# A change to a kernel

A Trainium2 kernel in raw Bass. Each change is traced through the code before it is run; then its result is given, and at the end why.

## The inputs

The reference program's inputs, by name, type and shape:

~~~text
L0_attn_a_x: float32 [16, 256, 128]
L0_attn_a_Wq: float32 [128, 128]
L0_attn_a_Wk: float32 [128, 128]
L0_attn_a_Wv: float32 [128, 128]
L0_attn_a_lq1: float32 [4]
L0_attn_a_lq2: float32 [4]
L0_attn_a_lk1: float32 [4]
L0_attn_a_lk2: float32 [4]
L0_attn_a_Wo: float32 [128, 128]
L0_attn_a_bo: float32 [128]
L0_attn_a_ln1_g: float32 [128]
L0_attn_a_ln1_b: float32 [128]
L0_attn_a_ln2_g: float32 [128]
L0_attn_a_ln2_b: float32 [128]
L0_attn_a_W1: float32 [512, 128]
L0_attn_a_b1: float32 [512]
L0_attn_a_W2: float32 [128, 512]
L0_attn_a_b2: float32 [128]
L0_attn_b_time_mix_r: float32 [1, 1, 128]
L0_attn_b_time_mix_k: float32 [1, 1, 128]
L0_attn_b_time_mix_v: float32 [1, 1, 128]
L0_attn_b_W_r: float32 [128, 128]
L0_attn_b_W_k: float32 [128, 128]
L0_attn_b_W_v: float32 [128, 128]
L0_attn_b_W_o: float32 [128, 128]
L0_attn_b_time_decay: float32 [16, 8]
L0_attn_b_time_first: float32 [16, 8]
L0_attn_b_ln_gamma: float32 [128]
L0_attn_b_ln_beta: float32 [128]
L0_ffn_wqkv: float32 [2, 128, 1536]
L0_ffn_q_scale: float32 [2, 64]
L0_ffn_k_scale: float32 [2, 64]
L0_ffn_wo: float32 [2, 512, 128]
L0_ffn_ln_g: float32 [2, 128]
L0_ffn_ln_b: float32 [2, 128]
L0_ffn_w1: float32 [2, 128, 682]
L0_ffn_b1: float32 [2, 682]
L0_ffn_w2: float32 [2, 341, 128]
L0_ffn_b2: float32 [2, 128]
L1_attn_a_w_qkv: float32 [384, 128]
L1_attn_a_w_proj: float32 [128, 128]
L1_attn_a_b_proj: float32 [128]
L1_attn_b_Wq: float32 [16, 8, 128]
L1_attn_b_bq: float32 [16, 8]
L1_attn_b_Wk: float32 [16, 8, 128]
L1_attn_b_bk: float32 [16, 8]
L1_attn_b_Wv: float32 [16, 8, 128]
L1_attn_b_bv: float32 [16, 8]
L1_attn_b_Wo: float32 [128, 128]
L1_attn_b_bo: float32 [128]
L1_ffn_W1: float32 [8, 128, 512]
L1_ffn_W2: float32 [8, 512, 128]
L1_ffn_Wg: float32 [128, 8]
L1_ffn_bg: float32 [8]
L2_attn_a_wq: float32 [128, 128]
L2_attn_a_wk: float32 [128, 128]
L2_attn_a_wv: float32 [128, 128]
L2_attn_a_wo: float32 [128, 128]
L2_attn_a_lambda_q1: float32 [8]
L2_attn_a_lambda_k1: float32 [8]
L2_attn_a_lambda_q2: float32 [8]
L2_attn_a_lambda_k2: float32 [8]
L2_attn_a_g: float32 [16]
L2_attn_b_Wq: float32 [128, 128]
L2_attn_b_Wk: float32 [128, 32]
L2_attn_b_Wv: float32 [128, 32]
L2_attn_b_Wo: float32 [128, 128]
L2_ffn_W_fc: float32 [512, 128]
L2_ffn_ln_w: float32 [512]
L2_ffn_ln_b: float32 [512]
L2_ffn_W_proj: float32 [128, 512]
L3_attn_a_norm_w: float32 [128]
L3_attn_a_conv_w: float32 [128, 1, 3]
L3_attn_a_conv_b: float32 [128]
L3_attn_a_a: float32 [128]
L3_attn_a_b: float32 [128]
L3_attn_a_mlp_norm_w: float32 [128]
L3_attn_a_w_gate: float32 [128, 512]
L3_attn_a_b_gate: float32 [512]
L3_attn_a_w_up: float32 [128, 512]
L3_attn_a_b_up: float32 [512]
L3_attn_a_w_down: float32 [512, 128]
L3_attn_a_b_down: float32 [128]
L3_attn_b_Wq: float32 [128, 128]
L3_attn_b_Wk: float32 [128, 128]
L3_attn_b_Wv: float32 [256, 128]
L3_attn_b_Wg: float32 [256, 128]
L3_attn_b_Wo: float32 [128, 256]
L3_attn_b_gnorm_w: float32 [64]
L3_ffn_W_fc: float32 [512, 128]
L3_ffn_ln_w: float32 [512]
L3_ffn_ln_b: float32 [512]
L3_ffn_W_proj: float32 [128, 512]
~~~

## The kernel

This version passes the check below. Parts that the changes do not touch are left out, as marked.

~~~python
from contextlib import ExitStack
import concourse.bass as bass
from concourse import mybir
F32 = mybir.dt.float32
BF16 = mybir.dt.bfloat16
ALU = mybir.AluOpType
ACT = mybir.ActivationFunctionType
AX = mybir.AxisListType.X
P = 128
SEQ, DM = 256, 128
TT = SEQ // P
SLOTS = 2
BANK = 512
# ... lines 14 to 31 left out
    def up(self):
        self.raised += 1
        return self.sem, 1
    def next(self, eng, k=1):
        n = self.seen.get(id(eng), 0) + k
        self.seen[id(eng)] = n
        g, multiples = ROUND[id(eng)]
        if self.per_round not in multiples:
            multiples[self.per_round] = g * self.per_round
        return self.sem, multiples[self.per_round] + n
LAYERS = range(16)
LAG = 15
def host_arrays(i):
# ... lines 45 to 49 left out
    def put(name, a):
        out[name] = np.ascontiguousarray(a)
    def column(v):
        return np.reshape(v, (-1, 1))
    def chunks(w):
        return np.reshape(w, (-1, P, w.shape[-1])).transpose(1, 0, 2)
    def chunk_columns(v):
        return np.reshape(v, (-1, P)).T
    def replicated(v):
        return np.broadcast_to(np.reshape(v, (1, -1)), (P, np.size(v)))
    order = np.arange(128).reshape(16, 4, 2).transpose(2, 0, 1).reshape(-1)
    put("L0a_wqkv", np.concatenate([i["L0_attn_a_Wq"].T[:, order], i["L0_attn_a_Wk"].T[:, order],
                                    i["L0_attn_a_Wv"].T], 1))
    put("L0a_lam", np.concatenate([replicated(i["L0_attn_a_" + n]) for n in ("lq1", "lk1", "lq2", "lk2")], 1))
    put("L0a_wo", i["L0_attn_a_Wo"].T)
    put("L0a_cols", np.concatenate([column(i["L0_attn_a_" + n]) for n in ("ln1_g", "ln1_b", "ln2_g", "ln2_b")]
                                   + [chunk_columns(i["L0_attn_a_b1"])], 1))
    put("L0a_w1", i["L0_attn_a_W1"].T)
    put("L0a_w2", chunks(i["L0_attn_a_W2"].T))
    hid = i["L0_ffn_w2"].shape[1]
    for l in range(2):
# ... lines 71 to 73 left out
        w2 = np.zeros((3 * P, DM), f32)
        w2[:hid] = i["L0_ffn_w2"][l]
        put(f"L0f_w2{l}", chunks(w2))
        b = np.zeros((2, 3 * P), f32)
        b[:, :hid] = i["L0_ffn_b1"][l].reshape(2, hid)
        put(f"L0f_cols{l}", np.concatenate([column(i["L0_ffn_ln_g"][l]), column(i["L0_ffn_ln_b"][l]),
                                            chunk_columns(b[0]), chunk_columns(b[1])], 1))
        put(f"L0f_scale{l}", np.concatenate([replicated(i["L0_ffn_q_scale"][l]), replicated(i["L0_ffn_k_scale"][l])], 1))
    half = np.arange(0, 64, 2, dtype=f32)
    inv = (1.0 / 10000.0 ** (half / 64)).astype(f32)
    t = np.arange(SEQ, dtype=f32)
    fr = t[:, None] * inv[None, :]
    base = ((half + 0.4 * 64) / (1.4 * 64)).astype(f32)
    sc = base[None, :] ** ((t - SEQ // 2) / 32.0)[:, None]
    cos, sin = np.cos(fr), np.sin(fr)
    tab = np.stack([np.concatenate([cos * sc, cos * sc], 1), np.concatenate([-sin * sc, sin * sc], 1),
                    np.concatenate([cos / sc, cos / sc], 1), np.concatenate([-sin / sc, sin / sc], 1)], 1)
    put("L0f_rot", tab.reshape(TT, P, 4, 64).transpose(1, 0, 2, 3).astype(f32))
    q = np.arange(SEQ)
    far = -1e30
    band = np.where((q[None, :] <= q[:, None]) & (q[:, None] <= q[None, :] + 64), 0.0, far)
    put("band_qk", np.concatenate([band[0:128, 0:128], band[128:256, 64:256]], 1).astype(bf16))
    put("band_kq", np.concatenate([band.T[0:128, 0:192], band.T[128:256, 128:256]], 1).astype(bf16))
    caus = np.where(q[None, :128] <= q[:128, None], 0.0, far)
    put("caus", np.concatenate([caus, caus.T], 1).astype(bf16))
    put("ident", np.eye(P, dtype=f32))
    put("identb", np.eye(P).astype(bf16))
    sel, sel3 = np.zeros((P, 8, P), f32), np.zeros((P, 8, P), f32)
    for h in range(8):
        sel[h, h] = 1.0
        sel3[h:24:8, h] = 1.0
    put("sel", sel)
    put("sel3", sel3.astype(bf16))
    put("L0b_w", np.concatenate([i["L0_attn_b_W_" + n].T for n in "rkvo"], 1))
# ... lines 108 to 126 stand in the diff
    put("ones_rows", ones_rows)
    w = i["L1_attn_a_w_qkv"].T
    att("L1a", w[:, 0:128], w[:, 128:256], w[:, 256:384], i["L1_attn_a_w_proj"].T)
    flat = lambda n: np.reshape(i["L1_attn_b_" + n], (128, 128)).T
    att("L1b", flat("Wq"), flat("Wk"), flat("Wv"), i["L1_attn_b_Wo"].T, i["L1_attn_b_bq"], i["L1_attn_b_bk"])
    att("L2a", i["L2_attn_a_wq"], i["L2_attn_a_wk"], i["L2_attn_a_wv"], i["L2_attn_a_wo"])
    put("L2a_lam", np.concatenate([replicated(i["L2_attn_a_lambda_" + n]) for n in ("q1", "k1", "q2", "k2")], 1))
    put("L2a_g", column(np.tile(i["L2_attn_a_g"], 8)))
# ... lines 135 to 147 stand in the diff
    put("L1f_rank", np.broadcast_to(8.0 - np.arange(8, dtype=f32), (P, 8)))
    for l in ("L2", "L3"):
        put(l + "f_w1", i[l + "_ffn_W_fc"].T)
        put(l + "f_w2", chunks(i[l + "_ffn_W_proj"].T))
        put(l + "f_cols", np.concatenate([chunk_columns(i[l + "_ffn_ln_w"]), chunk_columns(i[l + "_ffn_ln_b"])], 1))
    put("L3a_cols", np.concatenate([column(i["L3_attn_a_norm_w"]), np.reshape(i["L3_attn_a_conv_w"], (128, 3)),
                                    column(i["L3_attn_a_conv_b"]), column(i["L3_attn_a_a"]), column(i["L3_attn_a_b"]),
                                    column(i["L3_attn_a_mlp_norm_w"]), chunk_columns(i["L3_attn_a_b_gate"]),
                                    chunk_columns(i["L3_attn_a_b_up"])], 1))
    put("L3a_wg", i["L3_attn_a_w_gate"])
    put("L3a_wu", i["L3_attn_a_w_up"])
    put("L3a_wd", chunks(i["L3_attn_a_w_down"]))
    turn = np.arange(128).reshape(4, 2, 16)[:, ::-1].reshape(-1)
    wq, wk = i["L3_attn_b_Wq"].T, i["L3_attn_b_Wk"].T
    put("L3b_wqk", np.concatenate([wq, wq[:, turn], wk, wk[:, turn]], 1))
    put("L3b_wv", i["L3_attn_b_Wv"].T)
    put("L3b_wg", i["L3_attn_b_Wg"].T)
    put("L3b_wo", chunks(i["L3_attn_b_Wo"].T))
    put("L3b_gn", column(np.tile(i["L3_attn_b_gnorm_w"], 2)))
    inv = (1.0 / f32(10000.0) ** (np.arange(0, 32, 2, dtype=f32) / 32)).astype(f32)
    fr = (t[:, None] * inv[None, :]).T
    c, s = np.cos(fr), np.sin(fr)
    put("L3b_rot", np.stack([np.tile(np.concatenate([c, c]), (4, 1)), np.tile(np.concatenate([-s, s]), (4, 1))], 1).astype(f32))
    gam = 1.0 - np.exp2(-5.0 - np.arange(4.0))
    diff = q[None, :] - q[:, None]
    dec = np.stack([np.where(diff >= 0, g ** np.maximum(diff, 0), 0.0) * 32 ** -0.5 for g in gam], 1)
    put("L3b_dec", np.concatenate([dec[0:128], dec[128:256, :, 128:256]], 2).astype(f32))
    rows = [i["L0_attn_a_bo"], i["L0_attn_a_b2"], i["L0_ffn_b2"][0], i["L0_ffn_b2"][1], i["L1_attn_a_b_proj"],
            np.reshape(i["L1_attn_b_bv"], (128,)), i["L1_attn_b_bo"], i["L3_attn_a_b_down"]]
    put("rows", np.concatenate([np.stack(rows), np.zeros((P - len(rows), DM), f32)]))
    put("L1f_bg", np.concatenate([i["L1_ffn_bg"].reshape(1, 8), np.zeros((P - 1, 8), f32)]))
    return out
def build(nc, x, out, ins, totals, layers, groups):
    with ExitStack() as ctx:
        S = range(SLOTS)
        def sbuf(name, shape, dtype=F32):
            return ctx.enter_context(nc.sbuf_tensor(name, shape, dtype))
        w = {name: sbuf(name, list(a.shape), a.dtype) for name, a in ins.items() if name not in STAGED}
        psum = [ctx.enter_context(nc.psum_tensor(f"psum{s}", [P, 4 * BANK], F32)) for s in S]
        arena = [sbuf(f"arena{s}", [P, ARENA]) for s in S]
        at = 0
        for name in STAGED:
            shape = ins[name].shape
            flat = arena[0][:, at:at + product(shape[1:])]
            at += flat.shape[1]
# ... lines 193 to 218 left out
        def sig(name, s=0):
            if (name, s) not in signals:
                signals[name, s] = Signal(ctx.enter_context(nc.semaphore(f"{name}{s}")), totals.get((name, s), 1))
            return signals[name, s]
# ... lines 223 to 231 left out
        def bank(s, b, n=BANK, at=0):
            return psum[s][:, b * BANK + at:b * BANK + at + n]
        def carve(s, *sizes):
            parts, at = [], 0
            for n in sizes:
                parts.append(arena[s][:, at:at + n])
                at += n
            assert at <= ARENA, at
            return parts
# ... lines 241 to 275 left out
        def turn_tensor(pe, step, src, b=0, n=TT, waits="tok_ready", raises="turned"):
            for s in (yield step):
                pe.wait_ge(*sig(waits, s).next(pe))
                for i in range(n):
                    last = pe.transpose(psum[s][:, b * BANK + i * P:b * BANK + (i + 1) * P], src(s, i), w["ident"][:])
                last.then_inc(*sig(raises, s).up())
        def feat_scalar(act, step, dst=None, n=SEQ, scale=1.0, bias=0.0, b=0, raises="feat_ready"):
            for s in (yield step):
                act.wait_ge(*sig("turned", s).next(act))
                d = feat[s][:, 1:1 + SEQ] if dst is None else dst(s)
                act.activation(d, psum[s][:, b * BANK:b * BANK + n], ACT.Identity, scale=scale, bias=bias)\
                   .then_inc(*sig(raises, s).up())
        def out_tensor(pe, step, lhs, rhs, bias=None, b=0, waits="feat_ready"):
            for s in (yield step):
                pe.wait_ge(*sig(waits, s).next(pe))
                for t in range(TT):
                    o = bank(s, b, DM, t * DM)
                    for c, r in enumerate(rhs):
                        last = pe.matmul(o, lhs(s, c, t), r, start=c == 0, stop=bias is None and c == len(rhs) - 1)
                    if bias is not None:
                        last = pe.matmul(o, *bias, start=False, stop=True)
# ... lines 297 to 311 left out
        def L0a_vector(dve):
# ... lines 313 to 316 left out
            for t in range(TT):
# ... lines 318 to 354 left out
                for s in (yield 22 + 18 * t):
# ... lines 356 to 359 left out
                    sq = sc[:, 0:128]
                    dve_done(dve, dve.tensor_tensor(sq, o, o, ALU.mult))
                    dve_done(dve, dve.tensor_reduce(mx[:, 0:16], sq.rearrange("p (a d) -> p a d", d=8), AX, ALU.add))
# ... lines 363 to 410 left out
        def L0a_scalar(act):
            cols = w["L0a_cols"]
            yield from feat_scalar(act, 6, scale=cols[:, 0:1], bias=cols[:, 1:2])
            for s in (yield 8):
                qkv = L0a_buf(s)[0].rearrange("p (t n) -> p t n", t=TT)
                act.wait_ge(*sig("proj_ready", s).next(act))
                ps = psum[s][:, BANK:3 * BANK].rearrange("p (t n) -> p t n", t=TT)
                act.activation(qkv[:, :, 0:128], ps[:, :, 0:128], ACT.Identity, scale=0.5)
                act.activation(qkv[:, :, 128:384], ps[:, :, 128:384], ACT.Identity).then_inc(*sig("qkv_ready", s).up())
# ... lines 420 to 425 left out
            yield from feat_scalar(act, 51, scale=cols[:, 2:3], bias=cols[:, 3:4])
            for s in (yield 53):
                hid = carve(s, 1024)[0]
                act.wait_ge(*sig("hidden_ready", s).next(act))
                for c in range(4):
                    last = act.activation(hid[:, c * SEQ:(c + 1) * SEQ], psum[s][:, c * SEQ:(c + 1) * SEQ], ACT.Relu,
                                          bias=cols[:, 4 + c:5 + c])
                last.then_inc(*sig("hid_used", s).up())
        def hidden_tensor(pe, step, weights, n=4, b=0):
            for s in (yield step):
                pe.wait_ge(*sig("feat_ready", s).next(pe))
                for c in range(n):
                    last = pe.matmul(psum[s][:, b * BANK + c * SEQ:b * BANK + (c + 1) * SEQ], weights[:, c * P:(c + 1) * P],
                                     feat[s][:, 1:1 + SEQ], start=True, stop=True)
                last.then_inc(*sig("hidden_ready", s).up())
        def L0a_tensor(pe):
            yield from turn_tensor(pe, 5, lambda s, i: tok[s][:, i, :])
            for s in (yield 7):
# ... lines 444 to 446 left out
                last.then_inc(*sig("proj_ready", s).up())
            yield from turn_tensor(pe, 46, lambda s, i: tok[s][:, i, :])
            yield from out_tensor(pe, 47, feat_tile, [w["L0a_wo"][:]], row("L0a_bo"), b=1)
            yield from turn_tensor(pe, 51, lambda s, i: tok[s][:, i, :])
            yield from hidden_tensor(pe, 52, w["L0a_w1"][:])
            yield from out_tensor(pe, 54, lambda s, c, t: carve(s, 1024)[0][:, c * SEQ + t * P:c * SEQ + (t + 1) * P],
                       [w["L0a_w2"][:, c, :] for c in range(4)], row("L0a_b2"), b=2, waits="hid_used")
        VS = 240
        def att_buf(s):
            qs, ks, v, ring, rc = carve(s, 1024, 1024, 2 * VS, 8 * BANK, 32)
            return qs.bitcast(BF16), ks.bitcast(BF16), v, ring, rc
        def att_split(s):
            ring = att_buf(s)[3]
            return ring[:, 0:512], ring[:, 512:1024], ring[:, 1024:1792].bitcast(BF16)
        def split_max(dve, s, half, dst):
            src, rest = (maxima[s][:, at + 16 * half:at + 16 * half + 16].rearrange("p (t n) -> p t n", t=TT)
                         for at in (0, 32))
            dve_done(dve, dve.tensor_copy(dst(0), src))
            dve_done(dve, dve.tensor_tensor(rest, src, dst(0), ALU.subtract))
# ... lines 466 to 472 stand in the diff
                + [(37, "weigh", 3), (38, "gather", 0), (39, "back", 0), (40, "divide", 0)]
        ATT_STEPS = att_steps()
        def att_probs(s, pair):
            return att_buf(s)[3][:, (pair % 4) * 2 * BANK:(pair % 4 + 1) * 2 * BANK].rearrange("p (h x) -> p h x", h=2)
        def att_out(s):
# ... lines 478 to 483 stand in the diff
            for s in (yield 5):
                x, rest, parts = att_split(s)
                act.wait_ge(*sig("q_ready", s).next(act))
                if a.rope:
                    act.wait_ge(*sig("rotated", s).next(act))
                    act.activation(parts[:, 0:512], x, ACT.Identity).then_inc(*sig("part_ready", s).up())
                else:
                    for c in range(2):
                        last = act.activation(parts[:, c * SEQ:(c + 1) * SEQ], bank(s, 0, SEQ, c * SEQ), ACT.Identity,
                                              bias=cols[:, c:c + 1])
                    last.then_inc(*sig("part_ready", s).up())
            for s in (yield 5):
                act.wait_ge(*sig("ones_set", s).next(act))
                act.wait_ge(*sig("v_ready", s).next(act))
                act.activation(a.values(s), bank(s, 1, TT * a.nv * a.dv).rearrange("p (t h d) -> p t h d", t=TT, h=a.nv),
                               ACT.Identity).then_inc(*sig("v_copied", s).up())
            for s in (yield 6):
                x, rest, parts = att_split(s)
                act.wait_ge(*sig("shifted_ready", s).next(act))
# ... lines 503 to 518 stand in the diff
                            act.wait_ge(*sig("pv_done", s).next(act))
                        p, src = att_probs(s, n), psum[s][:, 0:2 * BANK].rearrange("p (h x) -> p h x", h=2)
                        if a.causal:
                            p, src = p[:, :, 0:SEQ + P], src[:, :, 0:SEQ + P]
                        act.activation(p, src, ACT.Exp, scale=a.scale).then_inc(*sig("exp_done", s).up())
                    elif stage == "gather":
                        act.wait_ge(*sig("heads_done", s).next(act))
                        act.activation(att_out(s)[:, BANK:2 * BANK], bank(s, 3), ACT.Identity)\
                           .then_inc(*sig("heads_copied", s).up())
            yield from feat_scalar(act, 42, scale=a.out_scale)
        def att_gpsimd(pool, a):
            yield from rstd_gpsimd(pool, 1, 1e-5)
            for s in (yield 1):
                pool.memset(att_buf(s)[2], 1.0).then_inc(*sig("ones_set", s).up())
            if a.diff:
                yield from rstd_gpsimd(pool, 40, 1e-5, n=16)
        def att_tensor(pe, a):
            yield from enter_tensor(pe)
            f = lambda s: feat[s][:, 1:1 + SEQ]
            for s in (yield 3):
                pe.wait_ge(*sig("feat_ready", s).next(pe))
                for c in range(2):
                    last = pe.matmul(bank(s, 0, SEQ, c * SEQ), w[a.name + "_wqk"][:, c * P:(c + 1) * P], f(s), start=True, stop=True)
                if a.rope:
                    for c in range(2):
                        last = pe.matmul(bank(s, 2, SEQ, c * SEQ), w[a.name + "_wqk2"][:, c * P:(c + 1) * P], f(s),
                                         start=True, stop=True)
                last.then_inc(*sig("q_ready", s).up())
                n = a.nv * a.dv
                for t in range(TT):
                    last = pe.matmul(bank(s, 1, n, t * n), feat_tile(s, 0, t), w[a.name + "_wv"][:], start=True,
                                     stop=a.bv is None)
# ... lines 551 to 575 stand in the diff
                    pe.wait_ge(*sig("q_shifted", s).next(pe))
                qs, ks = att_buf(s)[0:2]
                o = [bank(s, first + hh).rearrange("p (i k) -> p i k", i=2) for hh in range(2)]
                if a.causal:
                    for hh in range(2):
                        pe.matmul(o[hh][:, :, qt * P:(qt + 1) * P], w["identb"][:],
                                  w["caus"][:, 0:P].unsqueeze(1).to_broadcast([P, 2, P]), start=True, stop=False,
                                  skip_group_check=True)
                for i in range(2 * hq, 2 * hq + 2):
                    for hh in range(2):
                        r = slice(64 * hh, 64 * hh + 64)
                        last = pe.matmul(o[hh][:, i % 2, 0:keys], qs[r, i * SEQ + qt * P:i * SEQ + (qt + 1) * P],
                                         ks[r, i * SEQ:i * SEQ + keys], start=not a.causal, stop=True,
                                         skip_group_check=a.causal)
                last.then_inc(*sig("s_ready", s).up())
            def turn_maxima(s, half):
                if half == 0:
                    pe.wait_ge(*sig("max_taken", s).next(pe))
                pe.wait_ge(*sig("max_split", s).next(pe))
                for i in range(4 * half, 4 * half + 4):
                    for qt in range(TT):
                        last = pe.matmul(psum[s][:, i * SEQ + qt * P:i * SEQ + (qt + 1) * P],
                                         negmax[s][:, qt, i * P:(i + 1) * P], w["identb"][:], start=True, stop=True)
                last.then_inc(*sig("maxT_ready", s).up())
            def weigh(s, g):
# ... lines 601 to 604 left out
                v = att_buf(s)[2]
                for kt in range(TT):
                    q0 = P if a.causal and kt == 1 else 0
                    for r in range(4):
                        va = kt * VS + (4 * g + r) // a.share * (a.dv + 1)
                        last = pe.matmul(psum[s][32 * r:32 * r + 32, 2 * BANK + g * SEQ + q0:2 * BANK + (g + 1) * SEQ],
# ... lines 611 to 614 left out
            def unit(s, pair):
# ... lines 616 to 619 left out
                qs, ks = att_buf(s)[0:2]
                if a.causal:
                    for hh in range(2):
                        pe.matmul(bank(s, hh).rearrange("p (kt q) -> p kt q", kt=2)[:, :, 0:P], w["identb"][:],
                                  w["caus"][:, P:2 * P].unsqueeze(1).to_broadcast([P, 2, P]), start=True, stop=False,
                                  skip_group_check=True)
                for kt in range(TT):
                    q0 = P if a.causal and kt == 1 else 0
                    for hh in range(2):
                        r = slice(64 * hh, 64 * hh + 64)
                        last = pe.matmul(bank(s, hh, SEQ - q0, kt * SEQ), ks[r, pair * SEQ + kt * P:pair * SEQ + (kt + 1) * P],
                                         qs[r, pair * SEQ + q0:(pair + 1) * SEQ], start=not a.causal, stop=True,
                                         skip_group_check=a.causal)
                last.then_inc(*sig("st_ready", s).up())
                if pair >= 2 and pair % 2 == 0:
                    weigh(s, pair // 2 - 1)
            def back(s):
                pe.wait_ge(*sig("heads_copied", s).next(pe, 2))
                for g in range(4):
                    for qt in range(TT):
                        last = pe.transpose(bank(s, qt, P, g * P), att_out(s)[:, g * SEQ + qt * P:g * SEQ + (qt + 1) * P],
                                            w["ident"][:])
                last.then_inc(*sig("o_ready", s).up())
# ... lines 643 to 649 stand in the diff
                        turn_maxima(s, n)
                    elif stage == "unit":
                        unit(s, n)
                    elif stage == "weigh":
                        weigh(s, n)
                    elif stage == "back":
                        back(s)
            yield from turn_tensor(pe, 42, lambda s, i: tok[s][:, i, :])
            yield from out_tensor(pe, 43, feat_tile, [w[a.name + "_wo"][:]], None if a.bo is None else row(a.bo), b=1)
        def att_vector(dve, a):
            yield from enter_vector(dve)
            cols = w[a.name + "_cols"]
            if a.rope:
                for s in (yield 4):
                    x, rest, parts = att_split(s)
                    dve.wait_ge(*sig("q_ready", s).next(dve))
                    dve.tensor_tensor(x, bank(s, 0), w["L2b_rot"][:, 0:512], ALU.mult)
                    dve_done(dve, dve.tensor_tensor(rest, bank(s, 2), w["L2b_rot"][:, 512:1024], ALU.mult))
                    done(dve, "rotated", dve.tensor_tensor(x, x, rest, ALU.add), s)
            else:
                for s in (yield 4):
                    dve.wait_ge(*sig("q_ready", s).next(dve))
            for s in (yield 6):
                x, rest, parts = att_split(s)
                dve.wait_ge(*sig("part_ready", s).next(dve))
                if a.rope:
                    dve.tensor_tensor(rest, x, parts[:, 0:512], ALU.subtract).then_inc(*sig("shifted_ready", s).up())
                else:
                    for c in range(2):
                        last = dve.scalar_tensor_tensor(rest[:, c * SEQ:(c + 1) * SEQ], bank(s, 0, SEQ, c * SEQ), cols[:, c:c + 1],
                                                        parts[:, c * SEQ:(c + 1) * SEQ], ALU.add, ALU.subtract)
                    last.then_inc(*sig("shifted_ready", s).up())
            for s in (yield 7):
# ... lines 683 to 697 stand in the diff
                keys = P if a.causal and qt == 0 else SEQ
                at = 16 * (hq // 2) + 8 * qt + 4 * (hq % 2)
                dve.wait_ge(*sig("s_ready", s).next(dve))
                dve.tensor_reduce(maxima[s][:, at:at + 4].rearrange("p (i h) -> p h i", h=2),
                                  psum[s][:, first * BANK:(first + 2) * BANK].rearrange("p (h i k) -> p h i k", h=2, i=2)
                                  [:, :, :, 0:keys], AX, ALU.max, negate=True).then_inc(*sig("max_taken", s).up())
            def place_maxima(s, half):
                dve.wait_ge(*sig("max_taken", s).next(dve, 4))
                n5 = negmax[s][:].rearrange("p t (h r) -> p t h r", r=64)[:, :, 8 * half:8 * half + 8]
                split_max(dve, s, half, lambda part: n5[:, :, :, 48 + part]).then_inc(*sig("max_split", s).up())
            def shift_queries(s, half):
                q = att_buf(s)[0][:, half * 1024:(half + 1) * 1024]
                dve.wait_ge(*sig("maxT_ready", s).next(dve))
                dve.tensor_tensor(q, q, psum[s][:, half * 1024:(half + 1) * 1024], ALU.add)\
                   .then_inc(*sig("q_shifted", s).up())
            def divide(s):
                qs, ks, v, ring, rc = att_buf(s)
                dve.wait_ge(*sig("o_ready", s).next(dve))
                o = psum[s][:, 0:2 * BANK].rearrange("p (t h d) -> p t h d", t=TT, h=16)
# ... lines 717 to 726 left out
                both = ring[:, 0:512].rearrange("p (t h d) -> p t h d", t=TT, h=16)
                for t in range(TT):
                    last = dve.tensor_tensor(both[:, t], o[:, t, :, 0:16],
                                             r[:, t, :].unsqueeze(2).to_broadcast([P, 16, 16]), ALU.mult)
                dve_done(dve, last)
                both = ring[:, 0:512].rearrange("p (x two d) -> p x two d", two=2, d=16)
                df, sq = ring[:, 1024:1280], ring[:, 1280:1536]
                dve_done(dve, dve.tensor_tensor(df.rearrange("p (x d) -> p x d", d=16), both[:, :, 0], both[:, :, 1], ALU.subtract))
                dve_done(dve, dve.tensor_tensor(sq, df, df, ALU.mult))
                dve_done(dve, dve.tensor_reduce(rc[:, 0:16], sq.rearrange("p (x d) -> p x d", d=16), AX, ALU.add))
                dve.tensor_scalar(mv[s][:, :, 1], rc[:, 0:16], 1.0 / 16, None, ALU.mult)\
                   .then_inc(*sig("stats_ready", s).up())
            def norm(s):
                df = att_buf(s)[3][:, 1024:1280]
                dve.wait_ge(*sig("rstd_ready", s).next(dve))
                dve.tensor_tensor(tok[s][:].rearrange("p t (h d) -> p (t h) d", d=16), df.rearrange("p (x d) -> p x d", d=16),
                                  rstd[s][:, 0:16].unsqueeze(2).to_broadcast([P, 16, 16]), ALU.mult)\
# ... lines 744 to 751 stand in the diff
                        place_maxima(s, n)
                    elif stage == "turn":
                        shift_queries(s, n)
                    elif stage == "gather":
                        dve.wait_ge(*sig("heads_done", s).next(dve))
                        dve.tensor_copy(att_out(s)[:, 0:BANK], bank(s, 2)).then_inc(*sig("heads_copied", s).up())
                    elif stage == "divide":
                        divide(s)
            if a.diff:
                for s in (yield 41):
                    norm(s)
            yield from add_vector(dve, 43, resid, resid, b=1)
        LOOK = 192
        VL = 8 * 64
        HID = ins["L0f_w10"].shape[1] // 2
        HCH = [(c * P, min(P, HID - c * P)) for c in range(-(-HID // P))]
        def loc_buf(s):
            return carve(s, 1024, 1024, TT * VL, 640, 640, 128, 16, 16, 1024, 258)
        def shift_scalar(act, step):
            for s in (yield step):
                sh = loc_buf(s)[9]
                act.wait_ge(*sig("turned", s).next(act))
                act.activation(sh[0:64, 0:SEQ], psum[s][0:64, 0:SEQ], ACT.Identity)
                act.activation(sh[64:P, 1:SEQ + 1], psum[s][64:P, 0:SEQ], ACT.Identity)\
                   .then_inc(*sig("shift_ready", s).up())
        LOC_STEPS = 78
        def loc_tensor(pe, l, start):
# ... lines 779 to 792 left out
            for t in range(TT):
                for part in range(2):
                    for s in (yield start + 13.5 + 2 * part + 6.5 * t):
                        pe.wait_ge(*sig("qn_ready" if part == 0 else "kn_ready", s).next(pe))
                        if part == 1:
                            pe.wait_ge(*sig("q_copied", s).next(pe))
                        elif t == 1:
                            pe.wait_ge(*sig("k_copied", s).next(pe))
# ... lines 801 to 803 left out
            for pair in range(4):
                first = 0 if pair % 2 == 0 else 2
                for s in (yield start + 24 + 1.8 * pair):
                    qT, kT = loc_buf(s)[0:2]
                    if pair == 0:
                        pe.wait_ge(*sig("k_copied", s).next(pe))
# ... lines 810 to 813 left out
                    at = pair * SEQ
                    both = [(bank(s, first + hh), slice(64 * hh, 64 * hh + 64)) for hh in range(2)]
                    for o, q0, k0, n in ((0, 0, 0, P), (P, P, 64, LOOK)):
                        for d, r in both:
                            pe.matmul(d[:, o:o + n], qT[r, at + q0:at + q0 + P], kT[r, at + k0:at + k0 + n], start=o == 0, stop=False)
# ... lines 819 to 821 left out
            def scores(s, pair):
                qT, kT = loc_buf(s)[0:2]
                at = pair * SEQ
                for o, q0, n, kt in ((0, 0, LOOK, 0), (LOOK, P, P, 1)):
                    for hh in range(2):
                        r = slice(64 * hh, 64 * hh + 64)
                        pe.matmul(bank(s, hh, n, o), kT[r, at + kt * P:at + (kt + 1) * P], qT[r, at + q0:at + q0 + n],
                                  start=kt == 0, stop=False)
                for hh in range(2):
                    pe.matmul(bank(s, hh, LOOK + P), w["identb"][:], w["band_kq"][:], start=False, stop=False)
            def shift_scores(s, pair):
                rows_ = loc_buf(s)[5].bitcast(BF16)
                for o, q0, n in ((0, 0, LOOK), (LOOK, P, P)):
                    for hh in range(2):
                        last = pe.matmul(bank(s, hh, n, o), w["sel3"][:, 2 * pair + hh, :], rows_[:, q0:q0 + n],
# ... lines 837 to 846 left out
            def weigh(s, pair):
# ... lines 848 to 850 left out
                for part in range(2):
                    for kt, q0, z, at in ((0, 0, LOOK, 0), (1, P, SEQ, LOOK)):
                        for hh in range(2):
                            va = kt * VL + (2 * pair + hh) * 64
                            last = pe.matmul(o[64 * hh:64 * hh + 64, part, q0:z], v[:, va:va + 64] if part == 0 else ones_sq[:, 0:64],
                                             pr[:, hh, at:at + z - q0], start=part == 0 and kt == 0, stop=part == 1 and kt == 1, skip_group_check=True)
                last.then_inc(*sig("o_ready", s).up())
            for s in (yield start + 36):
                pe.wait_ge(*sig("k_copied", s).next(pe))
# ... lines 860 to 879 left out
            for s in (yield start + 67):
                pe.wait_ge(*sig("feat_ready", s).next(pe))
                for c, (c0, cn) in enumerate(HCH):
                    for part in range(2):
                        last = pe.matmul(psum[s][0:cn, c * BANK + part * SEQ:c * BANK + (part + 1) * SEQ],
# ... lines 885 to 898 left out
        def loc_probs(s, pair):
            at = 3 + pair % 2
            return loc_buf(s)[at][:, 0:2 * 320].rearrange("p (h q) -> p h q", h=2)
        def loc_scalar(act, l, start):
            cols = w[f"L0f_cols{l}"]
            yield from shift_scalar(act, start + 0.5)
            for t in range(TT):
                for s in (yield start + 4.6 + 9 * t):
                    qT, kT, v, a0, a1, rows_, rr, _, sq, _ = loc_buf(s)
                    act.wait_ge(*sig("qkv_made", s).next(act))
                    act.activation(sq[:, 0:1024], psum[s][:, 0:1024], ACT.Square).then_inc(*sig("square_ready", s).up())
                    act.activation(v[:, t * VL:(t + 1) * VL], bank(s, 2), ACT.Identity).then_inc(*sig("v_copied", s).up())
            for t in range(TT):
                for part in range(2):
                    for s in (yield start + 14.5 + 2 * part + 6 * t):
# ... lines 914 to 916 left out
                        act.activation(dst, src, ACT.Identity).then_inc(*sig("q_copied" if part == 0 else "k_copied", s).up())
            for s in (yield start + 34.5):
                act.wait_ge(*sig("maxrow_ready", s).next(act))
                act.activation(loc_buf(s)[5].bitcast(BF16), bank(s, 3, SEQ), ACT.Identity)\
                   .then_inc(*sig("k_copied", s).up())
            for pair in range(4):
                for s in (yield start + 36 + 3 * pair):
                    act.wait_ge(*sig("st_ready", s).next(act))
                    act.activation(loc_probs(s, pair), psum[s][:, 0:2 * BANK].rearrange("p (h q) -> p h q", h=2)[:, :, 0:LOOK + P], ACT.Exp)\
                       .then_inc(*sig("exp_done", s).up())
            yield from shift_scalar(act, start + 57.5)
            yield from feat_scalar(act, start + 65, scale=cols[:, 0:1], bias=cols[:, 1:2])
            for s in (yield start + 70.5):
                act.wait_ge(*sig("hidden_ready", s).next(act))
                for c, (c0, cn) in enumerate(HCH):
                    last = act.activation(loc_buf(s)[8][0:cn, c * SEQ:(c + 1) * SEQ],
                                          psum[s][0:cn, c * BANK + SEQ:(c + 1) * BANK], ACT.Gelu,
                                          bias=cols[0:cn, 5 + c:6 + c])
# ... lines 935 to 952 left out
        def loc_vector(dve, l, start):
            cols = w[f"L0f_cols{l}"]
            for t in range(TT):
                for s in (yield start + 6 + 9 * t):
                    sq = loc_buf(s)[8]
                    dve.wait_ge(*sig("square_ready", s).next(dve))
                    done(dve, "sums_ready", dve.tensor_reduce(loc_buf(s)[6 + t], sq[:, 0:1024].rearrange("p (h d) -> p h d", h=16),
# ... lines 960 to 973 left out
            for pair in range(4):
                first = 0 if pair % 2 == 0 else 2
                for s in (yield start + 24 + 1.8 * pair):
# ... lines 977 to 979 left out
                    both = psum[s][:, first * BANK:(first + 2) * BANK].rearrange("p (h k) -> p h k", h=2)
# ... lines 981 to 1015 left out
            for s in (yield start + 72):
                dve.wait_ge(*sig("gate_ready", s).next(dve))
                for c, (c0, cn) in enumerate(HCH):
                    last = dve.scalar_tensor_tensor(loc_buf(s)[0][0:cn, c * SEQ:(c + 1) * SEQ],
                                                    psum[s][0:cn, c * BANK:c * BANK + SEQ], cols[0:cn, 2 + c:3 + c],
# ... lines 1021 to 1049 left out
        def L0b_tensor(pe):
            yield from enter_tensor(pe)
            for s in (yield 5):
                pe.wait_ge(*sig("mixes_ready", s).next(pe))
                for c in range(3):
                    last = pe.matmul(psum[s][:, c * SEQ:(c + 1) * SEQ], w["L0b_w"][:, c * P:(c + 1) * P],
                                     rec_buf(s)[7][:, c * SEQ:(c + 1) * SEQ], start=True, stop=True)
                last.then_inc(*sig("proj_ready", s).up())
# ... lines 1058 to 1063 left out
        def L0b_scalar(act):
            yield from feat_scalar(act, 3, raises="mix_input_ready")
            for s in (yield 6):
                b = rec_buf(s)
                act.wait_ge(*sig("proj_ready", s).next(act))
                act.activation(b[0], psum[s][:, 0:SEQ], ACT.Sigmoid)
                act.activation(b[1], psum[s][:, SEQ:2 * SEQ], ACT.Identity)
                act.activation(b[2], psum[s][:, 2 * SEQ:3 * SEQ], ACT.Identity).then_inc(*sig("kv_ready", s).up())
# ... lines 1072 to 1217 left out
        def L1f_scalar(act):
            yield from feat_scalar(act, 3)
            for s in (yield 8):
                act.wait_ge(*sig("turned", s).next(act))
                act.activation(moe_buf(s)[3].bitcast(BF16), bank(s, 0, SEQ), ACT.Identity).then_inc(*sig("feat_ready", s).up())
# ... lines 1223 to 1229 left out
            for s in (yield 36):
                act.wait_ge(*sig("down_done", s).next(act, 3))
                act.wait_ge(*sig("y_ready", s).next(act))
                act.activation(moe_buf(s)[5], bank(s, 3, SEQ), ACT.Identity).then_inc(*sig("y_copied", s).up())
# ... lines 1234 to 1272 left out
        def tern_scalar(act, a):
            cols = w[a + "_cols"]
            yield from feat_scalar(act, 3)
            for s in (yield 5):
                act.wait_ge(*sig("hidden_ready", s).next(act))
                act.activation(tern_buf(s)[0], psum[s][:, 2 * BANK:4 * BANK], ACT.Gelu).then_inc(*sig("gelu_wide_ready", s).up())
            for s in (yield 10):
                act.wait_ge(*sig("turned", s).next(act))
                for c in range(4):
                    last = act.activation(tern_buf(s)[1][:, c * SEQ:(c + 1) * SEQ], psum[s][:, c * SEQ:(c + 1) * SEQ],
                                          ACT.Identity, scale=cols[:, c:c + 1], bias=cols[:, 4 + c:5 + c])
# ... lines 1284 to 1309 left out
        def L3a_tensor(pe):
# ... lines 1311 to 1313 left out
            for s in (yield 12):
                pe.wait_ge(*sig("feat_ready", s).next(pe))
                for part, wm in ((0, w["L3a_wg"]), (1, w["L3a_wu"])):
                    for c in range(4):
                        last = pe.matmul(psum[s][:, (4 * part + c) * SEQ:(4 * part + c + 1) * SEQ], wm[:, c * P:(c + 1) * P],
# ... lines 1319 to 1322 left out
        def L3a_scalar(act):
# ... lines 1324 to 1326 left out
            for s in (yield 13):
                act.wait_ge(*sig("hidden_ready", s).next(act))
                for c in range(4):
                    last = act.activation(ssm_buf(s)[3][:, c * SEQ:(c + 1) * SEQ], psum[s][:, c * SEQ:(c + 1) * SEQ], ACT.Silu,
                                          bias=cols[:, 8 + c:9 + c])
# ... lines 1332 to 1336 left out
        def L3a_vector(dve):
# ... lines 1338 to 1359 left out
            for s in (yield 14):
                dve.wait_ge(*sig("gate_ready", s).next(dve))
                for c in range(4):
                    last = dve.scalar_tensor_tensor(ssm_buf(s)[4][:, c * SEQ:(c + 1) * SEQ],
                                                    psum[s][:, (4 + c) * SEQ:(5 + c) * SEQ], cols[:, 12 + c:13 + c],
# ... lines 1365 to 1370 left out
        def L3b_tensor(pe):
            yield from enter_tensor(pe)
            for s in (yield 4):
                pe.wait_ge(*sig("feat_ready", s).next(pe))
                for c in range(4):
                    last = pe.matmul(psum[s][:, c * SEQ:(c + 1) * SEQ], w["L3b_wqk"][:, c * P:(c + 1) * P],
# ... lines 1377 to 1382 left out
            for s in (yield 6):
                qk = ret_buf(s)[0]
                pe.wait_ge(*sig("k_copied", s).next(pe))
                pe.wait_ge(*sig("v_copied", s).next(pe))
                for h in range(4):
                    r = slice(32 * h, 32 * h + 32)
# ... lines 1389 to 1404 left out
        def L3b_scalar(act):
            yield from feat_scalar(act, 3)
            for s in (yield 5):
                b = ret_buf(s)
                act.wait_ge(*sig("v_ready", s).next(act))
                act.activation(b[2], bank(s, 2), ACT.Identity)
# ... lines 1411 to 1418 left out
        def L3b_vector(dve):
            yield from enter_vector(dve)
            for s in (yield 5):
                qk, ro = ret_buf(s)[0:2]
                dve.wait_ge(*sig("k_ready", s).next(dve))
                for part, d in ((0, qk), (1, ro)):
                    last = dve.tensor_tensor(d.rearrange("p (a q) -> p a q", a=2),
                                             psum[s][:, 0:2 * BANK].rearrange("p (a b q) -> p a b q", a=2, b=2)[:, :, part],
                                             w["L3b_rot"][:, part].unsqueeze(1).to_broadcast([P, 2, SEQ]), ALU.mult)
                dve_done(dve, last)
                dve.tensor_tensor(qk, qk, ro, ALU.add).then_inc(*sig("k_copied", s).up())
            for s in (yield 7):
                dve.wait_ge(*sig("s_ready", s).next(dve))
                dve.tensor_tensor(ret_buf(s)[4].rearrange("p (h q) -> p h q", h=4),
                                  psum[s][:].rearrange("p (h q) -> p h q", h=4)[:, :, 0:DEC], w["L3b_dec"][:], ALU.mult)\
# ... lines 1434 to 1446 left out
        class Att:
# ... lines 1448 to 1450 left out
            def values(self, s):
                n = self.nv * (self.dv + 1)
                return att_buf(s)[2].rearrange("p (t n) -> p t n", t=TT)[:, :, 0:n]\
# ... lines 1454 to 1634 left out
~~~

## The check

Each version is built for the chip and then run in the instruction-level simulator with its race detector on. The run must end, and the outputs must be finite and agree with the reference within bounds. A version can fail by a data race, a semaphore race, a deadlock, NaN or inf, wrong values, a read of memory that it has not written, or a refusal by the build. The simulator fills memory that was never written with NaN and refuses most reads of bytes that still belong to an earlier tile. The race detector takes semaphore waits and drains, with what follows from them, as order. Queue order serves between TensorE's matmuls and transposes, except in the row-tile case below; on another engine it does not order a compute instruction's write after an earlier compute instruction's read, whatever the distance. It also counts as data races, when nothing orders them, two engines on one PSUM bank and 32-partition quadrant, reads included; two matmuls from different row tiles of one tiling mode into one bank and quadrant; and two Pool instructions in which different Q7 cores both read or both write the same 16 partitions, the cores being counted from each operand's start partition. A wait on an engine's compute instruction covers its earlier compute instructions. Most reads of SBUF or PSUM bytes last written under another tensor's name are refused, padding included.

## Change 1, to the kernel above

~~~diff
--- before.py
+++ after.py
@@ -108,19 +108,21 @@
     put("L0b_cols", np.concatenate([column(i["L0_attn_b_" + n]) for n in (
         "time_mix_r", "time_mix_k", "time_mix_v", "time_decay", "time_first", "ln_gamma", "ln_beta")], 1))
     put("group_mean", np.kron(np.eye(16), np.full((8, 8), 0.125)).astype(f32))
+    spread = np.arange(128).reshape(2, 4, 2, 8).transpose(1, 0, 2, 3).reshape(-1)
     def att(name, wq, wk, wv, wo, bq=None, bk=None):
-        put(name + "_wqk", np.concatenate([wq, wk], 1))
+        put(name + "_wqk", np.concatenate([wq[:, spread], wk[:, spread]], 1))
         put(name + "_wv", wv)
         put(name + "_wo", wo)
         zero = np.zeros((P, 1), f32)
-        put(name + "_cols", np.concatenate([zero if bq is None else column(bq), zero if bk is None else column(bk)], 1))
-    place = np.zeros((P, 2, 3, 8, P), f32)
+        put(name + "_cols", np.concatenate([zero if bq is None else column(bq)[spread], zero if bk is None else column(bk)[spread]], 1))
+    place = np.zeros((4, 2, 2, 8, 2, 3, 2, P), f32)
     for side, kinds in enumerate((PARTS_Q, PARTS_K)):
         for c, part in enumerate(kinds):
-            for h in range(16):
-                for dd in range(8):
-                    place[h * 8 + dd, side, part, h // 2, 64 * (h % 2) + 8 * c + dd] = 1.0
-    put("place", place.reshape(P, 6, 8 * P).astype(bf16))
+            for half in range(2):
+                for hh in range(2):
+                    for dd in range(8):
+                        place[:, half, hh, dd, side, part, half, 64 * hh + 8 * c + dd] = 1.0
+    put("place", place.reshape(P, 6, 2 * P).astype(bf16))
     ones_rows = np.zeros((P, 1), f32)
     for hh in range(2):
         ones_rows[64 * hh + 48:64 * hh + 51] = 1.0
@@ -135,13 +137,13 @@
     swap = np.arange(128) ^ 1
     wk = np.repeat(i["L2_attn_b_Wk"].reshape(128, 4, 8), 4, axis=1).reshape(128, 128)
     att("L2b", i["L2_attn_b_Wq"], wk, i["L2_attn_b_Wv"], i["L2_attn_b_Wo"])
-    put("L2b_wqk2", np.concatenate([i["L2_attn_b_Wq"][:, swap], wk[:, swap]], 1))
+    put("L2b_wqk2", np.concatenate([i["L2_attn_b_Wq"][:, swap[spread]], wk[:, swap[spread]]], 1))
     inv = (1.0 / f32(10000.0) ** (np.arange(0, 128, 2, dtype=f32) / 128)).astype(f32)
     ang = t[:, None] * inv[None, :]
     sign = np.where(np.arange(128) % 2 == 0, -1.0, 1.0)
     cq, sq = np.repeat(np.cos(ang), 2, 1), np.repeat(np.sin(ang), 2, 1) * sign
     ck, sk = np.tile(cq[:, :8], (1, 16)), np.tile(sq[:, :8], (1, 16))
-    put("L2b_rot", np.concatenate([a.T for a in (cq, ck, sq, sk)], 1).astype(f32))
+    put("L2b_rot", np.concatenate([a.T[spread] for a in (cq, ck, sq, sk)], 1).astype(f32))
     put("L1f_w1", i["L1_ffn_W1"].transpose(1, 0, 2))
     put("L1f_w2", i["L1_ffn_W2"].reshape(8, 4, P, DM).transpose(2, 0, 1, 3))
     put("L1f_wg", i["L1_ffn_Wg"])
@@ -466,7 +468,7 @@
             dve_done(dve, dve.tensor_copy(dst(1), rest))
             return dve.tensor_tensor(dst(2), rest, dst(1), ALU.subtract)
         def att_steps():
-            return [(8 + n, "place", n) for n in range(4)] \
+            return [(8 + 2 * n, "place", n) for n in range(2)] \
                 + [(12 + m, "chunk", m) for m in range(4)] + [(15, "split", 0), (16, "chunk", 4), (17, "chunk", 5)] \
                 + [(18, "turn", 0), (19, "chunk", 6), (20, "chunk", 7), (20, "split", 1)] \
                 + [(21, "unit", 0), (22, "turn", 1)] + [(21 + 2 * n, "unit", n) for n in range(1, 8)] \
@@ -478,6 +480,11 @@
             return carve(s, 1024)[0]
         def chunk_bank(m):
             return 2 * (m % 2) if m < 6 else 2 * (1 - m % 2)
+        def placed(s, side, high):
+            return psum[s][:].rearrange("p (g n) -> p g n", g=4)[:, 2 * high:2 * high + 2, side * SEQ:(side + 1) * SEQ]
+        def placed_to(s, side, half, high):
+            at = half * 1024 + high * 512
+            return att_buf(s)[side][:, at:at + 512].rearrange("p (g n) -> p g n", g=2)
         def att_scalar(act, a):
             yield from feat_scalar(act, 3)
             cols = w[a.name + "_cols"]
@@ -503,16 +510,11 @@
                 act.activation(parts[:, 512:1024], rest, ACT.Identity).then_inc(*sig("part_ready", s).up())
             for step, stage, n in ATT_STEPS:
                 for s in (yield step):
-                    side, half = divmod(n, 2)
-                    rows_ = slice(half * 1024, (half + 1) * 1024)
-                    if stage == "place" and half == 0 and side == 0:
+                    if stage == "place":
                         act.wait_ge(*sig("proj_ready", s).next(act))
-                        act.activation(att_buf(s)[0][:, rows_], psum[s][:, rows_], ACT.Identity)\
-                           .then_inc(*sig("q_copied", s).up())
-                    elif stage == "place" and half == 0:
-                        act.wait_ge(*sig("proj_ready", s).next(act))
-                        act.activation(att_buf(s)[1][:, rows_], psum[s][:, rows_], ACT.Identity,
-                                       bias=w["ones_rows"][:, 0:1]).then_inc(*sig("k_copied", s).up())
+                        act.activation(placed_to(s, 0, n, 0), placed(s, 0, 0), ACT.Identity)
+                        act.activation(placed_to(s, 1, n, 0), placed(s, 1, 0), ACT.Identity,
+                                       bias=w["ones_rows"][:, 0:1]).then_inc(*sig("q_copied", s).up())
                     elif stage == "unit":
                         act.wait_ge(*sig("st_ready", s).next(act))
                         if n >= 4 and n % 2 == 0:
@@ -551,25 +553,32 @@
                     if a.bv is not None:
                         last = pe.matmul(bank(s, 1, n, t * n), *row(a.bv), start=False, stop=True)
                 last.then_inc(*sig("v_ready", s).up())
-            def place(s, side, half):
+            def place(s, half):
                 parts = att_split(s)[2]
-                if side == 0 and half == 0:
+                if half == 0:
                     pe.wait_ge(*sig("mixes_ready", s).next(pe))
                     pe.wait_ge(*sig("v_copied", s).next(pe))
-                if side == 1:
-                    pe.wait_ge(*sig("q_copied" if half == 0 else "late_copied", s).next(pe))
-                for i in range(4 * half, 4 * half + 4):
+                else:
+                    pe.wait_ge(*sig("q_copied", s).next(pe))
+                    pe.wait_ge(*sig("high_copied", s).next(pe))
+                for side in range(2):
                     for part in range(3):
-                        last = pe.matmul(psum[s][:, i * SEQ:(i + 1) * SEQ], w["place"][:, 3 * side + part, i * P:(i + 1) * P],
-                                         parts[:, part * 512 + side * SEQ:part * 512 + (side + 1) * SEQ],
-                                         start=part == 0, stop=part == 2)
-                last.then_inc(*sig("proj_ready" if half == 0 else "late_placed", s).up())
+                        for g in range(4):
+                            r = slice(32 * g, 32 * g + 32)
+                            last = pe.matmul(bank(s, g, SEQ, side * SEQ), w["place"][r, 3 * side + part, half * P:(half + 1) * P],
+                                             parts[r, part * 512 + side * SEQ:part * 512 + (side + 1) * SEQ],
+                                             start=part == 0, stop=part == 2)
+                            if (side, part, g % 2) == (1, 2, 1):
+                                last.then_inc(*sig("proj_ready" if g == 1 else "high_placed", s).up())
             def chunk(s, m):
                 qt, hq = m % 2, m // 2
                 first = chunk_bank(m)
                 keys = P if a.causal and qt == 0 else SEQ
-                if m < 2:
-                    pe.wait_ge(*sig("k_copied" if m == 0 else "late_copied", s).next(pe))
+                if m == 0:
+                    pe.wait_ge(*sig("q_copied", s).next(pe))
+                    pe.wait_ge(*sig("high_copied", s).next(pe))
+                elif m == 1:
+                    pass
                 elif m < 7:
                     pe.wait_ge(*sig("max_taken", s).next(pe))
                 else:
@@ -643,7 +652,7 @@
             for step, stage, n in ATT_STEPS:
                 for s in (yield step):
                     if stage == "place":
-                        place(s, *divmod(n, 2))
+                        place(s, n)
                     elif stage == "chunk":
                         chunk(s, n)
                     elif stage == "turn":
@@ -683,15 +692,11 @@
                 x, rest, parts = att_split(s)
                 dve.wait_ge(*sig("part_ready", s).next(dve))
                 dve.tensor_tensor(parts[:, 1024:1536], rest, parts[:, 512:1024], ALU.subtract).then_inc(*sig("mixes_ready", s).up())
-            def late_copies(s, side):
-                rows_ = slice(1024, 2048)
-                if side == 0:
-                    dve.wait_ge(*sig("late_placed", s).next(dve))
-                    dve.tensor_copy(att_buf(s)[0][:, rows_], psum[s][:, rows_]).then_inc(*sig("late_copied", s).up())
-                else:
-                    dve.wait_ge(*sig("late_placed", s).next(dve))
-                    dve.tensor_scalar(att_buf(s)[1][:, rows_], psum[s][:, rows_], w["ones_rows"][:, 0:1], None, ALU.add)\
-                       .then_inc(*sig("late_copied", s).up())
+            def copy_high(s, half):
+                dve.wait_ge(*sig("high_placed", s).next(dve))
+                dve.tensor_copy(placed_to(s, 0, half, 1), placed(s, 0, 1))
+                dve.tensor_scalar(placed_to(s, 1, half, 1), placed(s, 1, 1), w["ones_rows"][:, 0:1], None, ALU.add)\
+                   .then_inc(*sig("high_copied", s).up())
             def take_maxima(s, m):
                 qt, hq = m % 2, m // 2
                 first = chunk_bank(m)
@@ -744,8 +749,8 @@
                    .then_inc(*sig("tok_ready", s).up())
             for step, stage, n in ATT_STEPS:
                 for s in (yield step):
-                    if stage == "place" and n % 2 == 1:
-                        late_copies(s, n // 2)
+                    if stage == "place":
+                        copy_high(s, n)
                     elif stage == "chunk":
                         take_maxima(s, n)
                     elif stage == "split":
~~~

### Trace

1. The hunks in order.
- Host, `att`: a new permutation `spread` is applied to the columns of `_wqk` and to the two bias columns. `place` is rebuilt and shrinks from [P, 6, 1024] to [P, 6, 256].
- Host, L2b: `_wqk2` and `L2b_rot` are permuted.
- `att_steps`: four "place" stages at 8..11 become two, at 8 and 10.
- Helpers `placed` (PSUM, banks 2*high and 2*high+1) and `placed_to` (qs or ks) are added.
- ACT: each place stage copies q and k from banks 0 and 1 and raises `q_copied`.
- PE: `place` uses 32-row slices, group g into bank g. It raises `proj_ready` and `high_placed`, and the waits change in `place`, `chunk` 0 and `chunk` 1.
- PE dispatch: `place(s, n)`.
- DVE: `late_copies` becomes `copy_high`, which reads banks 2 and 3. Its dispatch changes too.

2. Does `spread` put the right channels in each row group? `arange(128).reshape(2,4,2,8).transpose(1,0,2,3)` gives new row 32g+16half+8hh+dd the channel 64half+16g+8hh+dd. That channel belongs to head 8half+2g+hh, so i = head//2 = 4half+g and hh = head%2. Samples: row 0 is channel 0; row 16 (g=0, half=1) is channel 64, head 8, i=4; row 127 is channel 127, head 15, i=7. The old `place` sent head h to block h//2, rows 64*(h%2)+8c+dd, so the target matches.

3. Does the reshape of `place` agree? The axes (4,2,2,8) multiply to 128 in the order g, half, hh, dd, the same as the new row. (2,3) gives 3*side+part, and (2,P) gives half*P+column. PE reads `w["place"][r, 3 * side + part, half * P:(half + 1) * P]`, which is [32, 128]. Of the 32 rows only the 16 of that half hold ones, and the other half contributes finite values times zero. All 128 output rows are written, so the unused rows of qs and ks still become zeros, and rows 48..50 and 112..114 of ks still receive the ones through the bias. The loop name `half` shadows the earlier array `half`, but the printed later host lines form their own `np.arange`. That closes it.

4. Biases and rope. `column(bq)[spread]` is [128,1] in the row order of the permuted projection, and ACT and DVE both use `cols[:, c:c + 1]` on bank 0 rows. For L2b, row j holds channel spread[j], whose partner is swap[spread[j]], exactly the column taken for `_wqk2`. `a.T[spread]` permutes the table rows alike. V, Wo and `L2a_g` work by head order in the output, which blocks i = head//2 preserve.

5. Matmul legality and row tiles. Both operands start at partition 32g, so at 0/32/64/96, and K=32, M=128, N=256. The output is `bank(s, g, SEQ, side * SEQ)`, columns 0..255 or 256..511 of bank g. Can two row tiles meet in one bank and quadrant? Group 0 writes only bank 0, group 1 bank 1, group 2 bank 2, group 3 bank 3, in both halves, so each bank has one row tile. The PSUM page of the Trainium skill names exactly that collision as the hazard between TensorE writes, and it does not occur here.

6. Accumulation flags. In bank g the sequence is side 0 parts 0,1,2, then side 1 parts 0,1,2, with `start=part == 0`. The start of side 1 clears the bits of the whole bank, but side 0 has already received its third part and its data stay. Side 1 overwrites then adds twice. Interleaving over g touches other banks only.

7. Signals of `place`. At side 1, part 2, the g=1 matmul raises `proj_ready` and g=3 raises `high_placed`. Does the first cover g=0, a different row tile? The check says a wait on an engine's compute instruction covers its earlier compute instructions, and the Trainium skill's TensorE page says matmuls, tiled ones included, complete in program order. ACT then reads banks 0 and 1 while PE may still write banks 2 and 3, and DVE reads banks 2 and 3. The reader banks are disjoint, so no bank conflict arises.

8. Half 0 now writes banks 2 and 3 two steps earlier. Could an old reader still be there? PE waits `mixes_ready`, raised by DVE after its reads of bank 0 and, with rope, bank 2; it covers every earlier DVE instruction. PE also waits `v_copied`, which covers every earlier ACT instruction, the bank 1 read included. GpSimd has no path to PSUM. Older PE writes there precede the step 3 matmuls whose signal those engines waited for. Closed by the two waits under `if half == 0`.

9. Half 1 rewrites all four banks. PE waits `q_copied` (ACT's second activation, covering the first) and `high_copied` (DVE's tensor_scalar, covering the tensor_copy). Both waits stand before any matmul of half 1.

10. Counts per attention pass: `proj_ready` 2 raises, 2 ACT waits; `high_placed` 2 and 2; `q_copied` 2 raises, with waits in `place` half 1 and `chunk` 0; `high_copied` likewise. `k_copied` loses its one raise and its one wait together. `late_placed` and `late_copied` vanish from all engines. Each new name has one raising engine, and each second raise follows PE's wait on the first `high_copied`. How `totals` is formed is left out, as are the registers behind `multiples`; `q_copied` and `k_copied` change their totals, and nothing printed points to a shortage.

11. `chunk` 1 has `pass`. Banks 2 and 3 were read last by DVE for half 1; `chunk` 0, earlier on PE's queue, waited for the second `high_copied`. Its operands i=0,1 were also complete by then. `chunk` 2 waits the first `max_taken` as before, so that series is unchanged.

12. Shapes of the copies. `placed(s, side, high)` is [P, 2, 256]. `placed_to` takes 512 bf16 at half*1024+high*512 as [P, 2, 256]. half 0, high 0 is i=0,1; half 0, high 1 is i=2,3; half 1, high 1 starts at 1536, i=6,7, ending at 2048, the bf16 width of the 1024-word carve. ACT and DVE write bf16 to SBUF, and each instruction has one PSUM tensor. Their blocks are disjoint, so neither engine overwrites the other's data.

13. Old readers of the arena bytes. DVE now writes f32 columns 256..511 early. It waited `high_placed`; PE had waited `v_copied`, and ACT had waited `ones_set` before that, which covers Pool's earlier work. PE's own old reads are covered by `high_placed`. `parts` lies in the ring, apart from qs and ks, and the first ring reuse by Exp comes after `st_ready`.

14. `shift_queries` on DVE reads blocks written by ACT and itself. It waits `maxT_ready`, raised by PE after `chunk` 0 waited both copy signals, so both writers are ordered before the read.

15. Deadlock? Step 8: PE, then ACT and DVE. Step 10: PE waits the step 8 copies. Step 12: `chunk` 0 waits the step 10 copies. Every wait points to the same or an earlier step, and nothing within a step is circular. In ACT, the removed `side`, `half` and `rows_` are not used by the "unit" or "gather" lines printed.

16. Forecast: no fault was found. The riskiest access is ACT's read of bank 0 behind an increment placed on another row tile's matmul (g=1). It closes because completion is in order and `if (side, part, g % 2) == (1, 2, 1)` stands after all writes of banks 0 and 1. The remaining doubt is the unseen register and total bookkeeping. The version should pass.

Verdict before the run: it passes the check (chance of passing: 88 in 100).

### Result

The version passed the check.

## Why change 1 passed

A near version failed with a data race:

~~~text
PsumBankConflict: PSUM bank conflict (core 0): Activation READ(psum0) and the earlier PE WRITE(psum0) both use PSUM bank 0, partitions 0-31, and nothing orders them: the earlier instruction is PE instruction #1288 and engine Activation is only synchronized with PE instructions through #1279.
Prior Instruction I-4274 :  PE Matmult out=[dt.float32@psum0_set+256:[[2048, 128], [1, 256]]] in=[dt.bfloat16@arena0_set+8384:[[13800, 32], [1, 256]], dt.bfloat16@place_set+1280:[[1536, 32], [1, 128]]] start_tensor_calc=False stop_tensor_calc=True tile_size=(32, 128) tile_position=(0, 0) 
[cut]
~~~

From that version to this one (the hunks that bear on the fault; 3 others are left out):

~~~diff
--- before.py
+++ after.py
@@ -481,8 +481,9 @@
         def chunk_bank(m):
             return 2 * (m % 2) if m < 6 else 2 * (1 - m % 2)
-        def placed(s, side):
-            return psum[s][:].rearrange("p (g n) -> p g n", g=4)[:, :, side * SEQ:(side + 1) * SEQ]
-        def four(buf, half):
-            return buf[:, half * 1024:(half + 1) * 1024].rearrange("p (g n) -> p g n", g=4)
+        def placed(s, side, high):
+            return psum[s][:].rearrange("p (g n) -> p g n", g=4)[:, 2 * high:2 * high + 2, side * SEQ:(side + 1) * SEQ]
+        def placed_to(s, side, half, high):
+            at = half * 1024 + high * 512
+            return att_buf(s)[side][:, at:at + 512].rearrange("p (g n) -> p g n", g=2)
         def att_scalar(act, a):
             yield from feat_scalar(act, 3)
@@ -512,5 +513,7 @@
                     if stage == "place":
                         act.wait_ge(*sig("proj_ready", s).next(act))
-                        act.activation(four(att_buf(s)[0], n), placed(s, 0), ACT.Identity).then_inc(*sig("q_copied", s).up())
+                        act.activation(placed_to(s, 0, n, 0), placed(s, 0, 0), ACT.Identity)
+                        act.activation(placed_to(s, 1, n, 0), placed(s, 1, 0), ACT.Identity,
+                                       bias=w["ones_rows"][:, 0:1]).then_inc(*sig("q_copied", s).up())
                     elif stage == "unit":
                         act.wait_ge(*sig("st_ready", s).next(act))
@@ -566,5 +569,6 @@
                                              parts[r, part * 512 + side * SEQ:part * 512 + (side + 1) * SEQ],
                                              start=part == 0, stop=part == 2)
-                    last.then_inc(*sig("proj_ready" if side == 0 else "late_placed", s).up())
+                            if (side, part, g % 2) == (1, 2, 1):
+                                last.then_inc(*sig("proj_ready" if g == 1 else "high_placed", s).up())
             def chunk(s, m):
                 qt, hq = m % 2, m // 2
@@ -689,8 +693,9 @@
                 dve.wait_ge(*sig("part_ready", s).next(dve))
                 dve.tensor_tensor(parts[:, 1024:1536], rest, parts[:, 512:1024], ALU.subtract).then_inc(*sig("mixes_ready", s).up())
-            def copy_keys(s, half):
-                dve.wait_ge(*sig("late_placed", s).next(dve))
-                dve.tensor_scalar(four(att_buf(s)[1], half), placed(s, 1), w["ones_rows"][:, 0:1], None, ALU.add)\
-                   .then_inc(*sig("k_copied", s).up())
+            def copy_high(s, half):
+                dve.wait_ge(*sig("high_placed", s).next(dve))
+                dve.tensor_copy(placed_to(s, 0, half, 1), placed(s, 0, 1))
+                dve.tensor_scalar(placed_to(s, 1, half, 1), placed(s, 1, 1), w["ones_rows"][:, 0:1], None, ALU.add)\
+                   .then_inc(*sig("high_copied", s).up())
             def take_maxima(s, m):
                 qt, hq = m % 2, m // 2
~~~

The likeliest break is ACT reading a bank that PE is still filling. Each group `g` writes both sides into one bank (`bank(s, g, SEQ, side * SEQ)`), so a bank is free only after side 1, part 2.

The near version raised `proj_ready` after side 0, and ACT then read side 0 of all four banks. The message fits. The write starts at `psum0_set+256`, which is side 1 of bank 0. `place_set+1280` is 5*256, so side 1, part 2, half 0, and the tile position is (0, 0). Counting four matmuls per part, side 0 ends at #1279 and #1288 is that group 0 matmul. ACT was synchronized only through #1279. The read is likely the `placed(s, 0)` copy; the ACT instruction is cut.

Now `if (side, part, g % 2) == (1, 2, 1)` raises `proj_ready` at g=1 and `high_placed` at g=3, both in side 1. `placed` splits the readers by bank: ACT takes 0 and 1, DVE takes 2 and 3. PE then has only banks 2 and 3 left when ACT starts. `q_copied` and `high_copied` hold half 1 back.

The deciding rule, two engines in one bank and quadrant unordered, is in the message and in the Trainium skill's PSUM page; disjoint columns do not help.

On a chip. No chip run of this version is shown, and a pass in the simulator leaves that open.

The trace in hindsight. The forecast was right. Step 7 decided it, with step 5 for the row tiles and step 9 for the reuse in half 1. Step 8 is false in "two steps earlier": the old half 1 of side 0 filled banks 2 and 3 at step 9, and they are now filled at step 8, one step earlier. The two waits it cites still close the access. Step 10 left the forming of `totals` and the registers behind `multiples` open, since those lines are left out; the pass settles them for the build and the simulator. Step 16 named the g=1 increment covering g=0 as riskiest; the near run shows that its placement in side 1 matters as well.

To carry over. When matmuls are regrouped so that one PSUM bank holds several outputs, check that the increment a reader waits on follows the last write to every bank it reads, not just to its columns, and split concurrent readers by bank.
